# A change to a kernel

A Trainium2 kernel in raw Bass. Each change is traced through the code before it is run; then its result is given, and at the end why.

## The inputs

From the reference program:

~~~python
kernel_name = 'mk_conv_preact_d4_conv_nchw48_r2_64373b'
~~~

The reference program's inputs, by name, type and shape:

~~~text
x: float32 [4, 48, 128, 128]
L0_conv_qkv_w: float32 [144, 48, 1, 1]
L0_conv_dw_w: float32 [144, 1, 3, 3]
L0_conv_proj_w: float32 [48, 48, 1, 1]
L0_conv_temperature: float32 [1, 1, 1]
L1_conv_down_w: float32 [48, 48, 5]
L1_conv_down_b: float32 [48]
L1_conv_right_w: float32 [48, 48, 5]
L1_conv_right_b: float32 [48]
L1_conv_left_w: float32 [48, 48, 5]
L1_conv_left_b: float32 [48]
L2_conv_down_w: float32 [48, 48, 5]
L2_conv_down_b: float32 [48]
L2_conv_right_w: float32 [48, 48, 5]
L2_conv_right_b: float32 [48]
L2_conv_left_w: float32 [48, 48, 5]
L2_conv_left_b: float32 [48]
L3_conv_W1: float32 [48, 16]
L3_conv_b1: float32 [16]
L3_conv_gamma: float32 [8]
L3_conv_beta: float32 [8]
L3_conv_dw_w: float32 [8, 1, 3, 3]
L3_conv_dw_b: float32 [8]
L3_conv_pw_w: float32 [8, 8, 1, 1]
L3_conv_pw_b: float32 [8]
L3_conv_W2: float32 [8, 48]
L3_conv_b2: float32 [48]
~~~

## The kernel

This version passes the check below. Parts that the changes do not touch are left out, as marked.

~~~python
from contextlib import ExitStack
import concourse.bass as bass
from concourse import mybir
ALU = mybir.AluOpType
ACT = mybir.ActivationFunctionType
AX = mybir.AxisListType.X
F32 = mybir.dt.float32
ds = bass.ds
NB, C, H, W = 4, 48, 128, 128
HALF = 64
P = HALF + C
LO, HI = slice(0, C), slice(HALF, P)
K2, J2 = H // 2, W // 2
SUB = K2 * J2
IMG = 2 * SUB
COLS = NB * IMG
BN = 512
NSTAT = IMG // BN
GN_EPS = 1e-5
NORM_FLOOR_SQ = 1e-24
IN_ROWS = 16
IN_COLS = IN_ROWS * W
LOADS = H // IN_ROWS
BLK = 8
NBLK = K2 // BLK
ZSUB = (BLK + 2) * J2
PAIRS = 4 * NBLK
QK = 2 * C
STEPS = H - 1
PASSES = 4
CHUNK = 2048
NCH = COLS // CHUNK
PER = IMG // CHUNK
VCH = 2
V_COLS = 5120
TOK = 48
HID = 16
G = HID // 2
TCOLS = H * W * C // 128
TPAIRS = TCOLS // (2 * TOK)
GROUPS = TPAIRS // 4
GW = W + 2
WQ = 16
NQ = W // WQ
LN_EPS = 1e-5
TWO = 2
X_STATS = 1 + NB * LOADS
SLOTS = (0, 2, 5, 8, 11, 14)
N_CONST = 11
SAVES = 4
RAW_SAVED = ((32, 32 * SAVES), (64, 96))
N_GATE = 6 + 2 * G
N_SCAN_DMA = 2 + 6 * 10
N_BAND = G * 3 * 5
ATT_LINKS = 8
MLP_LINKS = 10
EARLY = 10
class Chain:
    def __init__(self, eng, sem):
        self.eng, self.sem, self.links, self.turn = eng, sem, 0, None
    def enter(self, turn, rate):
        self.turn, self.rate, self.first = turn, rate, self.links
    def leave(self, turns):
        assert self.links == self.first + self.rate, (self.links - self.first, self.rate)
        self.links, self.turn = self.first + turns * self.rate, None
    def link(self, ins):
        ins.then_inc(self.sem, 1)
        self.links += 1
        self.eng.wait_ge(self.sem, self.links if self.turn is None else self.turn * self.rate + self.links)
def build(nc, x, qkv_t, v_w, dw_t, dw_v, proj_t, temp, scan_w, scan_b,
          w1, b1, gamma, beta, gdw, gdw_b, gpw_t, gpw_b, w2, b2,
          ident_c, group_half_c, group_flat_c, saved, flat, out):
    with ExitStack() as ctx:
        def sb(name, shape):
            return ctx.enter_context(nc.sbuf_tensor(name, shape, F32))
        def sem(name):
            return ctx.enter_context(nc.semaphore(name))
# ... lines 78 to 97 left out
        image_n = image[0:P, :].rearrange("p (g n b) -> p g b n", g=2, b=2)
        def cut(at, dims, parts=128):
            n = 1
            for m in dims:
                n *= m
            v = work[0:parts, at:at + n]
            if len(dims) == 2:
                v = v.rearrange("p (a b) -> p a b", a=dims[0])
            elif len(dims) == 3:
                v = v.rearrange("p (a b c) -> p a b c", a=dims[0], b=dims[1])
            return v
        rows_in = [band[0:P, :, :].rearrange("p a b -> p (a b)")[:, 0:IN_COLS], cut(13300 - IN_COLS, [IN_COLS], P)]
        blk_z = [cut(i * 2 * ZSUB, [2 * ZSUB], P) for i in range(2)]
        blk_n = [cut((2 + i) * 2 * ZSUB, [2 * ZSUB], P) for i in range(2)]
        blk_2 = [r.rearrange("p (e s n) -> p e s n", e=2, s=2) for r in rows_in]
        at = 8 * ZSUB
        qkv_sb = cut(at, [3 * C], P)
        at += 3 * C
        qk_w = [cut(at + i * 6 * QK, [3, 2, QK], P) for i in range(2)]
        at += 12 * QK
        qk_w2 = cut(at, [2, QK], P)
        at += 2 * QK
        v_taps = cut(at, [9, P], C)
        at += 9 * P
        out_w = [cut(at + i * 3 * P, [3, P], P) for i in range(2)]
        at += 6 * P
        dw_sb = cut(at, [9, 3 * C], P)
        at += 27 * C
        gram = cut(at, [QK], QK)
        gram_d = cut(at + QK, [QK], QK)
        at += 2 * QK
        v_sb, proj_sb, logits, probs, probs_n, mix_t = (cut(at + i * C, [C], C) for i in range(6))
        ones = cut(at + 6 * C, [C], QK)
        at += 7 * C
        dwv_sb, temp_sb, col = cut(at, [9], C), cut(at + 9, [1], C), cut(at + 10, [8], QK)
        at += 18
        zero_row = cut(at, [J2], P)
        at += J2
        qk_sb = [cut(at + i * 4 * C * 2, [4 * C * 2]) for i in range(2)]
        at += 16 * C
        assert at <= 13300 - IN_COLS, at
        back = [cut(i * CHUNK, [CHUNK], P) for i in range(PER)]
        nat = [cut((PER + i) * CHUNK, [CHUNK], P) for i in range(2)]
        swap_tmp = cut((PER + 2) * CHUNK, [2, 64, 2], P)
        toks = image[:, 0:NB * TCOLS].rearrange("p (b n) -> p b n", b=NB)
        xn = image[:, NB * TCOLS:NB * TCOLS + TCOLS]
        hid = image[:, COLS - 2048:COLS]
        x_t = [cut(i * 512, [512]) for i in range(2)]
        at = 1024
        w1_sb = cut(at, [2 * HID], 97)
        at += 2 * HID
        pw_k = cut(at, [G, WQ])
        at += 128
        w2_k = cut(at, [TOK, WQ])
        at += TOK * WQ
        n_pad = cut(at, [G, GW])
        at += G * GW
        hid_t = cut(at, [2048])
        at += 2048
        dev, dev2, n_t, g_t, chm, spm = (cut(at + i * 1024, [1024]) for i in range(6))
        at += 6 * 1024
        s1, s2, s3, s4, s5 = (cut(at + i * 128, [128]) for i in range(5))
        at += 5 * 128
        assert at <= 13300, at
# ... lines 162 to 166 left out
        bank = [ctx.enter_context(nc.psum_tensor(f"bank{i}", [128, 512], F32)) for i in range(8)]
        bank_gram, bank_small, bank_wt = bank[2], bank[3], bank[4]
        bank_out = bank[5:7]
        bank_gn = bank[7]
        s_const = sem("s_const")
# ... lines 172 to 188 left out
        s_stage = sem("s_stage")
        s_pack = sem("s_pack")
        s_qk = sem("s_qk")
        s_qk_sb = sem("s_qk_sb")
# ... lines 193 to 236 left out
        def own_wait(eng, semaphore, value):
            if isinstance(value, int):
                eng.wait_ge(semaphore, value)
                return
            value = eng.compute_val(value)
            eng.wait_ge(s_gap, 2)
            eng.wait_ge(semaphore, value)
        SCANS = [(True, False, 0, False), (False, False, 0, True), (True, True, 1, False), (False, True, 2, False)]
        def line(g, along_w, at):
            return image_l[:, g, at % 2, :, at // 2, :] if along_w else image_l[:, g, at % 2, at // 2, :, :]
        def step_at(forward, n):
            return (n, n + 1) if forward else (STEPS - n, STEPS - 1 - n)
        def natural(eng, bp, q, m, a, half):
            src, lanes = (LO, HI)[half], (LO, HI)[a]
            o = nat[m % 2][lanes, :].rearrange("p (k s j q) -> p s k j q", k=BLK, s=2, j=J2)
            i0 = image_l[src, ds(bp, 1), :, ds(q * PER * BLK + m * BLK, BLK), :, a]
            i1 = back[m][src, :].rearrange("p (s k j b) -> p s k j b", s=2, k=BLK, b=2)[:, :, :, :, a]
            return eng.tensor_tensor(o[:, :, :, :, half], i0.rearrange("p g s k j -> p (g s) k j"), i1, ALU.add)
        def hidden_views(i):
            return (hid[:, i * 512:(i + 1) * 512].rearrange("p (g t c) -> p t g c", g=4, t=4),
                    bank[2 + i][:, :].rearrange("p (t g c) -> p t g c", t=4, g=4))
        TAPS = [(LO, 0, 0, 1), (LO, 1, 0, 0), (HI, 0, 0, 2), (HI, 1, 0, 1), (LO, 1, 1, 2), (HI, 0, 1, 0)]
        def conv_rows(sub):
            return [(0, 1, -1), (1, 0, 0), (2, 1, 0)] if sub == 0 else [(0, 0, 0), (1, 1, 0), (2, 0, 1)]
        @block.sync
        def _(sp):
            rows = x.rearrange("b c h w -> b c (h w)")
            sp.wait_ge(s_gap, 2)
            with sp.Fori(0, NB) as b:
                with sp.Fori(0, LOADS // 2) as q:
                    for m in range(2):
                        sp.wait_ge(s_split, b * LOADS + q * 2 + m + 1)
                        src = rows[ds(b, 1), :, ds(q * 2 * IN_COLS + m * IN_COLS, IN_COLS)]
                        sp.dma_start(rows_in[m][LO, :], src.rearrange("b c n -> (b c) n")).then_inc(s_load[m], 16)
                        src = rows[ds(b, 1), :, ds(q * 2 * IN_COLS + m * IN_COLS + 1, IN_COLS - 1)]
                        sp.dma_start(rows_in[m][HI, 0:IN_COLS - 1],
# ... lines 273 to 308 left out
            def bring(c):
                for half, rows in enumerate((LO, HI)):
                    sp.dma_start(back[c % PER][rows, :],
                                 saved[0][half, :, c * CHUNK:(c + 1) * CHUNK]).then_inc(s_back[c % PER], 16)
            def save_columns(b, c0, c1):
                for half, rows in enumerate((LO, HI)):
                    sp.dma_start(saved[1][half, :, b * IMG + c0:b * IMG + c1],
                                 image[rows, b * IMG + c0:b * IMG + c1]).then_inc(s_keep[b // 2], 16)
            for c in range(PER):
                bring(c)
            for b in range(NB - 1):
                for m in range(PER):
                    if m < VCH:
                        sp.wait_ge(s_kept_v, b * VCH + m + 1)
                    else:
                        sp.wait_ge(s_kept_p, b * (PER - VCH) + m - VCH + 1)
                    bring((b + 1) * PER + m)
# ... lines 326 to 331 left out
            sp.wait_ge(s_keep[1], 96)
            with sp.Fori(0, NB // 2) as bp:
                with sp.Fori(0, NBLK // PER) as q:
                    for m in range(PER):
                        sp.wait_ge(s_res, bp * NBLK + PER * q + (m + 1))
                        sp.wait_ge(s_res_p, bp * NBLK + PER * q + (m + 1))
                        for half, rows in enumerate((LO, HI)):
                            kept_rows = saved[1][half].rearrange("p (g s n) -> p g s n", g=2, s=2)
                            src = kept_rows[:, ds(bp, 1), :, ds(q * PER * 2 * BN + m * 2 * BN, 2 * BN)]
# ... lines 341 to 350 left out
            def residual(b):
                sp.wait_ge(s_xn, b + 1)
                sp.dma_start(toks[:, b, :].rearrange("p (c w) -> p c w", c=C), grid[b]).then_inc(s_res3[b % 2], 16)
# ... lines 354 to 366 left out
        def _(pool):
            pool_chain = Chain(pool, s_pool)
            def ms(v, value):
                pool_chain.link(nc.gpsimd.memset(v, value))
            for s, n in ((s_split, TWO), (s_qk_sb, TWO), (s_gram, TWO), (s_x1, TWO), (s_res, PER), (s_res_p, PER),
                         (s_conv, 2 * NBLK), (s_qk, 4), (s_swap, 1), (s_add, TWO), (s_flat[0], 32), (s_flat[1], 32)):
                pool.sem_inc(s, n)
            for m in range(2):
                nc.gpsimd.memset(rows_in[m][32:HALF, :], 0.0).then_inc(s_gap, 1)
            pool.wait_ge(s_gap, 2)
            for m in range(2):
                ms(blk_n[m], 0.0)
                nc.gpsimd.memset(blk_z[m], 0.0).then_inc(s_border, 1)
                pool.wait_ge(s_border, m + 1)
            ms(ones, 1.0)
            ms(zero_row, 0.0)
            ms(qk_w[0], 0.0)
            ms(qk_w[1], 0.0)
            ms(qk_w2, 0.0)
            ms(v_taps, 0.0)
            ms(out_w[0], 0.0)
            nc.gpsimd.memset(out_w[1], 0.0).then_inc(s_zero, 1)
            pool.wait_ge(s_zero, 1)
            ms(scan_bias[:, :], 0.0)
            nc.gpsimd.memset(scan_wt[:, :, :, :], 0.0).then_inc(s_scan_w, 1)
            pool.wait_ge(s_scan_w, 1)
            for g in range(2):
                pool.wait_ge(s_state[g], 1)
            for m in range(PER):
                nc.gpsimd.memset(back[m][32:HALF, :], 0.0).then_inc(s_back_gap, 1)
            pool.wait_ge(s_back_gap, PER)
            pool.wait_ge(s_const, 16 * N_CONST)
            pool.wait_ge(s_gate_w, 16 * N_GATE)
            n = 0
            for c in range(G):
                for dx in range(3):
                    for dy in range(3):
                        tap = gdw_sb[:, c * 9 + dy * 3 + dx:c * 9 + dy * 3 + dx + 1]
                        if dy:
                            pool.wait_ge(s_band, n)
                            ins = nc.gpsimd.tensor_scalar(band_tmp[dy - 1], identp[:, dy:dy + 128], tap, None, ALU.mult)
                            ins.then_inc(s_band, 1)
                            pool.wait_ge(s_band, n + 1)
                            nc.gpsimd.tensor_tensor(band[:, c * 3 + dx, :], band[:, c * 3 + dx, :], band_tmp[dy - 1],
                                                    ALU.add).then_inc(s_band, 1)
                            n += 2
                        else:
                            nc.gpsimd.tensor_scalar(band[:, c * 3 + dx, :], identp[:, 0:128], tap, None,
                                                    ALU.mult).then_inc(s_band, 1)
                            n += 1
# ... lines 417 to 419 left out
            for g in range(2):
                pool.wait_ge(s_state[g], PASSES * STEPS + 1)
            with pool.Fori(0, NB) as b:
                for m in range(VCH, PER):
                    pool.wait_ge(s_back[m], b * 32 + 32)
# ... lines 425 to 427 left out
            for g in range(2):
                pool.wait_ge(s_state[g], 2 * (PASSES * STEPS + 1))
            with pool.Fori(0, NB // 2) as bp:
                with pool.Fori(0, NBLK // PER) as q:
                    for m in range(PER):
                        pool.wait_ge(s_back[m], bp * (NBLK * 8) + q * 32 + (32 * NB + 32))
# ... lines 434 to 436 left out
            pool.wait_ge(s_flat[1], 32 + 32 * NCH // 2)
            ms(w1_sb, 0.0)
            ms(n_pad, 0.0)
            for m in range(2):
                nc.gpsimd.memset(x_t[m][96:128, :], 1.0).then_inc(s_gate_zero, 1)
# ... lines 442 to 455 left out
            for o in range(G):
                nc.gpsimd.tensor_scalar(pw_k[:, o, :], s1[:, 0:WQ], pwr_sb[:, o:o + 1], None, ALU.mult)
            for e in range(TOK):
                last = nc.gpsimd.tensor_scalar(w2_k[:, e, :], s1[:, 0:WQ], w2r_sb[:, e:e + 1], None, ALU.mult)
            last.then_inc(s_band, 1)
            with pool.Fori(0, NB // 2) as t:
                for m in range(2):
                    pool.wait_ge(s_res3[m], 16 * t + 16)
# ... lines 464 to 467 left out
        def _(act):
# ... lines 469 to 476 left out
            def split(c):
                m, b, k0 = c % 2, c // LOADS, c % LOADS * BLK
                act.wait_ge(s_load[m], 32 * (c // 2 + 1))
                src = rows_in[m].rearrange("p (k s j q) -> p s k j q", k=BLK, s=2, j=J2)[:, :, :, :, 0]
                nc.scalar.copy(image_l[:, b // 2, :, k0:k0 + BLK, :, b % 2], src).then_inc(s_split, 1)
            for c in range(LOADS):
                split(c)
            def deviation(r, c0=0, c1=NB):
                act.wait_ge(s_gn_v, 3 * r + 3)
                nc.scalar.activation(gn_std[:, c0:c1], gn_var[:, c0:c1], ACT.Sqrt).then_inc(s_gn_std, 1)
# ... lines 487 to 506 left out
            def norms(b):
                act.wait_ge(s_sm_v, 5 * b + 1)
                nc.scalar.activation(col[:, 2:3], col[:, 1:2], ACT.Sqrt).then_inc(s_sm_a, 1)
            def exponentials(b):
                act.wait_ge(s_sm_v, 5 * b + 3)
                nc.scalar.activation(probs, logits, ACT.Exp, bias=col[0:C, 5:6],
                                     accum_out=col[0:C, 6:7]).then_inc(s_sm_a, 1)
# ... lines 514 to 523 left out
            def attention(b, last=False):
                for n in range(2):
                    own_wait(act, s_conv, b * 2 * NBLK + (2 * NBLK - 2 + 2 * n))
                    own_wait(act, s_qk, b * PAIRS + (PAIRS + 4 * n))
                    stage(b + 1, n, n)
                norms(b)
                own_wait(act, s_qk, b * PAIRS + (PAIRS + 8))
                stage(b + 1, 2, 0)
                exponentials(b)
                own_wait(act, s_qk, b * PAIRS + (PAIRS + 12))
                stage(b + 1, 3, 1)
                with act.Fori(2, NBLK // 2 - 1) as h:
                    for u in range(2):
                        own_wait(act, s_qk, b * PAIRS + 8 * h + (PAIRS + 4 * u))
                        stage(b + 1, 2 * h + u, u)
                for n in range(NBLK - 2, NBLK):
                    own_wait(act, s_qk, b * PAIRS + (PAIRS + 4 * n))
                    stage(b + 1, n, n % 2)
                for n in range(2):
                    own_wait(act, s_qk, b * PAIRS + (2 * PAIRS + 4 * n))
                    stage(b, n, n)
                if last:
# ... lines 546 to 561 left out
            def normalise(layer, b, c0, c1):
                act.wait_ge(s_gn, 2 * layer + 3 + b // 2)
                act.wait_ge((s_save, s_keep)[layer][b // 2], RAW_SAVED[layer][b // 2])
                v = image_n[:, b // 2, b % 2, c0:c1]
                return nc.scalar.activation(v, v, ACT.Identity, bias=gn_shift[0:P, b:b + 1],
                                            scale=gn_scale[0:P, b:b + 1])
# ... lines 568 to 575 left out
            def exchange(along_w, i, n):
                def part(rows, s):
                    v = image_l[rows, :, s, :, ds(i, 1), :] if along_w else image_l[rows, :, s, ds(i, 1), :, :]
                    return v.rearrange("p g k j b -> p g (k j) b")
                own_wait(act, s_swap, n + 1)
                nc.scalar.copy(swap_tmp[HI], part(LO, 1)).then_inc(s_swap, 1)
                own_wait(act, s_swap, n + 2)
                nc.scalar.copy(part(LO, 1), part(HI, 0)).then_inc(s_swap, 1)
                own_wait(act, s_swap, n + 3)
                nc.scalar.copy(part(HI, 0), swap_tmp[HI]).then_inc(s_swap, 1)
            for layer in range(2):
                if layer:
# ... lines 588 to 626 left out
            def take_tokens(b, g):
                act.wait_ge(s_xt_p, b * GROUPS + (g + 1))
                nc.scalar.copy(x_t[0][0:96, :], bank[0][0:96, :]).then_inc(s_xt_a, 1)
            def gelu_twice(b):
                for i in range(4):
                    act.wait_ge(s_hid, b * GROUPS + 4 * (i + 1))
                    nc.scalar.activation(hid_t[:, i * 512:(i + 1) * 512], bank[2 + i][:, :], ACT.Gelu).then_inc(s_gelu, 1)
                act.wait_ge(s_gelu, b * 5 + 4)
                nc.scalar.activation(hid_t, hid_t, ACT.Gelu).then_inc(s_gelu, 1)
            def take_turned(b, first, dst):
                for i in range(2):
                    act.wait_ge(s_gt_p, b * 8 + (first + i))
                    nc.scalar.copy(dst[:, i * 512:(i + 1) * 512], bank[i][:, :]).then_inc(s_gt_a, 1)
            def mlp(b, more):
# ... lines 641 to 646 left out
                nc.scalar.activation(s4, s3, ACT.Sqrt).then_inc(s_ln_a, 1)
                for g in range(4, EARLY if more else 0, 2):
                    take_tokens(b + 1, g)
                act.wait_ge(s_ln, b * 2 + 2)
                nc.scalar.copy(n_pad[:, :, 1:1 + W].rearrange("p c (q w) -> p q c w", q=NQ),
                               spm.rearrange("p (q c w) -> p q c w", q=NQ, c=G)).then_inc(s_ln_a, 1)
                take_turned(b, 1, n_t)
                for g in range(EARLY, GROUPS if more else 0, 2):
                    take_tokens(b + 1, g)
                take_turned(b, 7, g_t)
# ... lines 657 to 661 left out
            gelu_twice(0)
            with act.Fori(0, NB - 1) as b:
                mlp(b, True)
            mlp(NB - 1, False)
        @block.tensor
        def _(pe):
            mm = nc.tensor.matmul
            def group_sums(r, parts, groups, c0=0, c1=NB, which=(0, 1)):
                for i in which:
                    pe.wait_ge(s_gn_v, 3 * r + 1 + i)
                    mm(bank_gn[0:parts, i * NB + c0:i * NB + c1], groups, (mean_var[:, :, 0], gn_sq[:, :])[i][0:parts, c0:c1],
                       start=True, stop=True).then_inc(s_gn_mm, 1)
            pe.wait_ge(s_const, 16 * N_CONST)
            group_sums(0, P, group_half[:, :], 0, 1)
            pe.wait_ge(s_wts, 1)
            def query_keys(stages, pairs, slots, gram_free, packed):
                def conv_pair(i):
                    n, sub, kp = i // 4, (i // 2) % 2, 2 * (i % 2)
                    if i % 4 == 0:
                        pe.wait_ge(s_stage, stages + (n + 1))
                        if packed is not None:
                            pe.wait_ge(s_pack, packed + (2 * n + 2))
                    pe.wait_ge(s_qk_sb, pairs + (i + 1))
                    for c in range(2):
                        dst = bank[i % 2][:, c * 2 * QK:(c + 1) * 2 * QK]
                        prods = [(buf, dy, s, dk) for buf in range(2) for dy, s, dk in conv_rows(sub)
                                 if packed is None or buf == 0 or dy == 2]
                        for t, (buf, dy, s, dk) in enumerate(prods):
                            o = s * ZSUB + (1 + 2 * (kp + c) + dk) * J2
                            last = mm(dst, (blk_z, blk_n)[buf][n % 2][:, o:o + 2 * J2],
                                      qk_w[buf][:, dy].rearrange("p a b -> p (a b)"),
                                      start=(t == 0), stop=(packed is None and t == len(prods) - 1))
                        for side in range(0 if packed is None else 2):
                            o = (kp + c) * 2 * J2
                            last = mm(dst[:, side * QK:(side + 1) * QK], blk_2[n % 2][:, side, sub, o:o + 2 * J2],
                                      qk_w2[:, side, :], start=False, stop=(side == 1))
                    last.then_inc(s_qk, 1)
                def gram_pair(i):
                    pe.wait_ge(s_qk_sb, pairs + (i + 1 + TWO))
                    if i == 0:
                        gram_free()
                    for c in range(4):
                        v = qk_sb[i % 2][:, c * QK:(c + 1) * QK]
                        last = mm(bank_gram[0:QK, 0:QK], v, v, start=(i == 0 and c == 0),
                                  stop=(i == PAIRS - 1 and c == 3))
                    last.then_inc(s_gram, 1)
                for i in range(PAIRS + 1):
                    if i < PAIRS:
                        conv_pair(i)
                    if i:
                        gram_pair(i - 1)
                    if i in slots:
                        slots[i]()
            def key_norms(b):
                own_wait(pe, s_sm_v, 5 * b + 2)
                mm(bank_small[0:C, 0:C], ones, gram_d[:, C:QK], start=True, stop=True).then_inc(s_sm_t, 1)
            def mixing(b):
                own_wait(pe, s_sm_v, 5 * b + 4)
                mm(bank_small[0:C, 64:64 + C], probs_n, proj_sb, start=True, stop=True).then_inc(s_sm_t, 1)
            def tap_weights(b):
                pe.wait_ge(s_sm_v, 5 * b + 5)
                for t in range(9):
                    last = mm(bank_wt[0:P, t * C:(t + 1) * C], v_taps[:, t, :], mix_t, start=True, stop=True)
                last.then_inc(s_sm_t, 1)
            def output_conv(b, stages, behind={}):
                pe.wait_ge(s_outw, b + 1)
                for n in range(NBLK):
                    pe.wait_ge(s_stage, stages + (n + 1))
                    for sub in range(2):
                        pe.wait_ge(s_x1, b * 2 * NBLK + (2 * n + sub + 1))
                        prods = [(buf, dy, s, dk) for buf in range(2) for dy, s, dk in conv_rows(sub)]
                        for t, (buf, dy, s, dk) in enumerate(prods):
                            o = s * ZSUB + (1 + dk) * J2
                            last = mm(bank_out[sub][0:P, :], out_w[buf][:, dy, :],
                                      (blk_z, blk_n)[buf][n % 2][:, o:o + BLK * J2],
                                      start=(t == 0), stop=(t == len(prods) - 1))
                        last.then_inc(s_conv, 1)
                        if (n, sub) in behind:
                            behind[n, sub]()
            query_keys(0, 0, {PAIRS - 2: lambda: group_sums(1, P, group_half[:, :], 1, NB)}, lambda: None, None)
            def next_query_keys(b):
                query_keys(b * 2 * NBLK + NBLK, b * PAIRS + PAIRS,
                           {SLOTS[2] - 1: lambda: key_norms(b), SLOTS[4] - 1: lambda: mixing(b),
                            SLOTS[5] - 1: lambda: tap_weights(b)},
                           lambda: pe.wait_ge(s_sm_v, 5 * b + 1),
                           b * 2 * NBLK)
            for b in range(NB - 2):
                next_query_keys(b)
                output_conv(b, b * 2 * NBLK + 2 * NBLK)
            next_query_keys(NB - 2)
            output_conv(NB - 2, (2 * NB - 2) * NBLK,
                        {(2, 0): lambda: key_norms(NB - 1), (5, 0): lambda: mixing(NB - 1),
                         (6, 0): lambda: tap_weights(NB - 1),
                         (6, 1): lambda: group_sums(2, P, group_half[:, :], 0, 2, (0,)),
                         (7, 1): lambda: group_sums(2, P, group_half[:, :], 0, 2, (1,))})
            output_conv(NB - 1, (2 * NB - 1) * NBLK)
            def step(layer, done, scan, n):
                forward, along_w, kind, _ = SCANS[scan]
                at, _ = step_at(forward, n)
                wt = scan_wt[:, 3 * layer + kind]
                for g in range(2):
                    pe.wait_ge(s_state[g], done + (layer * (PASSES * STEPS + 1) + 1))
                    src = line(g, along_w, at)
                    dst = bank[g][0:P, 0:2 * J2].rearrange("p (j b) -> p j b", b=2)
                    mm(dst, wt[:, 1], src, start=True, stop=False)
                    mm(dst[:, 1:J2, :], wt[:, 0], src[:, 0:J2 - 1, :], start=False, stop=False)
                    mm(dst[:, 0:J2 - 1, :], wt[:, 2], src[:, 1:J2, :], start=False, stop=True).then_inc(s_prod[g], 1)
            for layer in range(2):
                if layer:
                    group_sums(2 * layer + 2, P, group_half[:, :], 0, 2)
                group_sums(2 * layer + 3, P, group_half[:, :], 2, NB)
                pe.wait_ge(s_tail, layer + 1)
                if layer == 0:
                    pe.wait_ge(s_scan_c, 16 * N_SCAN_DMA)
                for scan in range(PASSES):
                    if scan == 2:
                        pe.wait_ge(s_swap, (2 * layer + 1) * 3 * K2 + 1)
# ... lines 779 to 782 left out
            def tokens(b, g0, g1, after=True):
                def turn_tokens(g):
                    if g >= 2:
                        pe.wait_ge((s_xt_a, s_xt_v)[g % 2], b * (GROUPS // 2) + g // 2)
                    for t in range(4):
                        o = (4 * g + t) * 2 * TOK
                        last = nc.tensor.transpose(bank[g % 2][0:2 * TOK, t * 128:(t + 1) * 128],
                                                   xn[:, o:o + 2 * TOK], ident)
                    last.then_inc(s_xt_p, 1)
                def hidden(g):
                    pe.wait_ge((s_xt_a, s_xt_v)[g % 2], b * (GROUPS // 2) + (g // 2 + 1))
                    if after and g % 8 == 0:
                        pe.wait_ge((s_hid_a, s_hid_v)[g // 8], b * 2)
                    lanes = slice(g % 4 * 2 * HID, (g % 4 + 1) * 2 * HID)
                    last = mm(bank[2 + g // 4][lanes, :], w1_sb, x_t[g % 2][0:97, :], start=True, stop=True)
                    last.then_inc(s_hid, 1)
                turn_tokens(g0)
# ... lines 800 to 803 left out
            def mlp(b, more):
# ... lines 805 to 821 left out
                for c in range(G):
                    for dx in range(3):
                        last = mm(bank[6 + c // 4][:, c % 4 * 128:(c % 4 + 1) * 128], band[:, c * 3 + dx, :],
                                  n_pad[:, c, dx:dx + W], start=(dx == 0), stop=(dx == 2))
                    if c % 4 == 3:
                        last.then_inc(s_gt_p, 1)
                for q in range(NQ):
                    if q % 4 == 0:
                        pe.wait_ge(s_gt_a, b * 4 + (q // 4 + 1))
                    last = mm(bank[q // 4][:, q % 4 * 128:(q % 4 + 1) * 128], n_t[:, q * 128:(q + 1) * 128],
                              pw_k.rearrange("p a b -> p (a b)"), start=True, stop=True)
                    if q % 4 == 3:
# ... lines 834 to 843 left out
                for f in range(2):
                    for q in range(NQ):
                        if q % 4 == 0 and f == 0:
                            pe.wait_ge(s_gt_a, b * 4 + (q // 4 + 3))
                        pe.wait_ge(s_add, b * 2 * NQ + (f * NQ + q + 1))
                        mm(bank[6 + q % 2][:, 0:TOK // 2 * WQ], g_t[:, q * 128:(q + 1) * 128],
                           w2_k[:, f * TOK // 2:(f + 1) * TOK // 2, :].rearrange("p a b -> p (a b)"),
                           start=True, stop=True).then_inc(s_proj, 1)
            pe.wait_ge(s_xn, 1)
            tokens(0, 0, GROUPS, False)
            pe.wait_ge(s_band, N_BAND + G + 1)
            with pe.Fori(0, NB - 1) as b:
                mlp(b, True)
            mlp(NB - 1, False)
        @block.vector
        def _(dve):
# ... lines 860 to 863 left out
            def take_stats(parts, b, c, src):
                dst = stat6[0:parts, ds(b, 1), ds(c * 6, 6)].rearrange("p b n -> p (b n)")
                return v.bn_stats(dst, src)
            def group_norm(r, parts, n_stat, c0=0, c1=NB, which=(0, 1, 2)):
                p, c = slice(0, parts), slice(c0, c1)
                if 0 in which:
                    for b in range(c0, c1):
                        last = v.bn_aggr(mean_var[p, b, :], stat6[p, b, 0:6 * n_stat])
                    last.then_inc(s_gn_v, 1)
                if 1 in which:
                    dve.wait_ge(s_gn_mm, 2 * r + 1)
                    link(v.tensor_copy(gn_mean[p, c], bank_gn[p, c]))
                    link(v.tensor_tensor(gn_off[p, c], mean_var[p, c, 0], gn_mean[p, c], ALU.subtract))
                    link(v.tensor_tensor(gn_sq[p, c], gn_off[p, c], gn_off[p, c], ALU.mult))
                    v.tensor_tensor(gn_sq[p, c], gn_sq[p, c], mean_var[p, c, 1], ALU.add).then_inc(s_gn_v, 1)
                if 2 in which:
                    dve.wait_ge(s_gn_mm, 2 * r + 2)
                    v.tensor_scalar(gn_var[p, c], bank_gn[p, NB + c0:NB + c1], GN_EPS, None, ALU.add).then_inc(s_gn_v, 1)
                    dve.wait_ge(s_gn_std, r + 1)
                    link(v.reciprocal(gn_scale[p, c], gn_std[p, c]))
                    v.scalar_tensor_tensor(out=gn_shift[p, c], in0=gn_mean[p, c], scalar=-1.0, in1=gn_scale[p, c],
                                           op0=ALU.mult, op1=ALU.mult).then_inc(s_gn, 1)
                    dve.wait_ge(s_gn, r + 1)
            v.memset(gn_std[:, :], 1.0)
            v.memset(gn_var[:, :], 1.0).then_inc(s_stat, 1)
            dve.wait_ge(s_const, 16 * N_CONST)
            dve.wait_ge(s_zero, 1)
            for rows, pos, buf, dx in TAPS:
                for dy in range(3):
                    v.tensor_tensor(qk_w[buf][rows, dy, pos, :], qkv_sb[rows, 0:QK], dw_sb[rows, dy * 3 + dx, 0:QK],
                                    ALU.mult)
            for side, dx in ((0, 0), (1, 2)):
                for dy, rows in enumerate((LO, HI)):
                    v.tensor_tensor(qk_w2[rows, side, :], qkv_sb[rows, 0:QK], dw_sb[rows, dy * 3 + dx, 0:QK], ALU.mult)
            for t in range(9):
                for cols in (LO, HI):
                    last = v.tensor_scalar(v_taps[:, t, cols], v_sb, dwv_sb[:, t:t + 1], None, ALU.mult)
            last.then_inc(s_wts, 1)
            def x_stats(c):
                dve.wait_ge(s_split, c + 1 + TWO)
                for s in range(2):
                    at = s * SUB + c % LOADS * BN
                    b = c // LOADS
                    last = take_stats(P, b, c % LOADS * 2 + s, image_n[:, b // 2, b % 2, at:at + BN])
                last.then_inc(s_stat, 1)
# ... lines 909 to 912 left out
            def take_pair(pairs, i):
                dve.wait_ge(s_qk, pairs + (i + 1 + 4))
                dve.wait_ge(s_gram, pairs + (i + 1))
                v.tensor_copy(qk_sb[i % 2], bank[i % 2][:, 0:4 * QK]).then_inc(s_qk_sb, 1)
            def softmax_step(b, t):
                if t == 0:
                    dve.wait_ge(s_gram, b * PAIRS + (PAIRS + TWO))
                    link(v.tensor_copy(gram, bank_gram[0:QK, 0:QK]))
                    link(v.tensor_tensor(gram_d, gram, ident[0:QK, 0:QK], ALU.mult))
                    link(v.tensor_reduce(col[:, 0:1], gram_d, AX, ALU.add))
                    v.tensor_scalar(col[:, 1:2], col[:, 0:1], NORM_FLOOR_SQ, None, ALU.max).then_inc(s_sm_v, 1)
                elif t == 1:
                    dve.wait_ge(s_sm_a, 2 * b + 1)
                    link(v.reciprocal(col[:, 3:4], col[:, 2:3]))
                    v.tensor_scalar(gram_d, ident[0:QK, 0:QK], col[:, 3:4], None, ALU.mult).then_inc(s_sm_v, 1)
                elif t == 2:
                    dve.wait_ge(s_sm_t, 3 * b + 1)
                    link(v.scalar_tensor_tensor(out=logits, in0=gram[0:C, C:QK], scalar=col[0:C, 3:4],
                                                in1=bank_small[0:C, 0:C], op0=ALU.mult, op1=ALU.mult))
                    link(v.tensor_scalar(logits, logits, temp_sb, None, ALU.mult))
                    link(v.tensor_reduce(col[0:C, 4:5], logits, AX, ALU.max))
                    v.tensor_scalar(col[0:C, 5:6], col[0:C, 4:5], -1.0, None, ALU.mult).then_inc(s_sm_v, 1)
                elif t == 3:
                    dve.wait_ge(s_sm_a, 2 * b + 2)
                    link(v.reciprocal(col[0:C, 7:8], col[0:C, 6:7]))
                    v.tensor_scalar(probs_n, probs, col[0:C, 7:8], None, ALU.mult).then_inc(s_sm_v, 1)
                elif t == 4:
                    dve.wait_ge(s_sm_t, 3 * b + 2)
                    v.tensor_copy(mix_t, bank_small[0:C, 64:64 + C]).then_inc(s_sm_v, 1)
                else:
                    dve.wait_ge(s_sm_t, 3 * b + 3)
                    taps = bank_wt[:, 0:9 * C].rearrange("p (y x c) -> p y x c", y=3, x=3)
                    for rows, pos, buf, dx in TAPS:
                        last = v.tensor_copy(out_w[buf][rows, :, (LO, HI)[pos]], taps[rows, :, dx, :])
                    last.then_inc(s_outw, 1)
            def pack(stages, n, sides=(0, 1)):
                dve.wait_ge(s_stage, stages + (n + 1))
                for side in sides:
                    src = (HI, LO)[side]
                    rows = blk_n[n % 2][src, :].rearrange("p (s n) -> p s n", s=2)
                    v.tensor_copy(blk_2[n % 2][HI, side], rows[:, :, J2:(BLK + 1) * J2])
                    v.tensor_copy(blk_2[n % 2][LO, side, 0], rows[:, 1, 0:BLK * J2])
                    last = v.tensor_copy(blk_2[n % 2][LO, side, 1], rows[:, 0, J2:(BLK + 1) * J2])
                    last.then_inc(s_pack, 1)
            def add_block(b, n, staged, between=None):
                for sub in range(2):
                    dve.wait_ge(s_conv, b * 2 * NBLK + 2 * n + (2 * NBLK + sub + 1))
                    if staged is not None:
                        dve.wait_ge(s_stage, staged)
                    dst = image_n[:, b // 2, b % 2, ds(sub * SUB + n * BN, BN)]
                    v.tensor_tensor(dst, dst, bank_out[sub][0:P, :], ALU.add).then_inc(s_x1, 1)
                    dve.wait_ge(s_x1, b * 2 * NBLK + 2 * n + (sub + 1 + TWO))
                    last = take_stats(P, b, 2 * n + sub, dst)
                    if between and sub == 0:
                        between()
                return last
            for i in range(PAIRS):
                take_pair(0, i)
                if 1 <= i <= (NB - 1) * LOADS:
                    x_stats(LOADS + i - 1)
                if i == PAIRS - 3:
                    dve.wait_ge(s_stat, X_STATS)
                    group_norm(1, P, NSTAT, 1, NB)
            pack(NBLK, 0)
            def take_all(b):
                for i in range(PAIRS):
                    take_pair(b * PAIRS + PAIRS, i)
                    if i % 4 in (1, 2) and i // 4 < NBLK - 1:
                        pack(b * 2 * NBLK + NBLK, i // 4 + 1, (i % 4 - 1,))
                    if i in SLOTS:
                        softmax_step(b, SLOTS.index(i))
            for b in range(NB - 2):
                take_all(b)
                with dve.Fori(0, NBLK - 1) as n:
                    add_block(b, n, b * 2 * NBLK + n + (2 * NBLK + 2))
                add_block(b, NBLK - 1, None, lambda: pack(b * 2 * NBLK + 3 * NBLK, 0)).then_inc(s_stat, 1)
            take_all(NB - 2)
            dve.wait_ge(s_stat, X_STATS + 2)
            for n in range(NBLK):
                last = add_block(NB - 2, n, (2 * NB - 2) * NBLK + n + 2 if n < NBLK - 1 else None)
                if n == NBLK - 1:
                    last.then_inc(s_stat, 1)
                for t in {0: (0,), 1: (1,), 2: (2,), 4: (3,), 5: (4,), 7: (5,)}.get(n, ()):
                    softmax_step(NB - 1, t)
                if n >= NBLK - 3:
                    group_norm(2, P, NSTAT, 0, 2, (n - NBLK + 3,))
            for n in range(NBLK):
                last = add_block(NB - 1, n, (2 * NB - 1) * NBLK + n + 2 if n < NBLK - 1 else None)
            last.then_inc(s_stat, 1)
            def step(layer, done, scan, n):
                forward, along_w, kind, ahead = SCANS[scan]
                _, at = step_at(forward, n)
                src = (at - 1) % H if ahead else at
                for g in range(2):
                    dve.wait_ge(s_prod[g], done + (layer * PASSES * STEPS + 1))
                    prod = bank[g][0:P, 0:2 * J2].rearrange("p (j b) -> p j b", b=2)
                    v.scalar_tensor_tensor(out=line(g, along_w, at), in0=prod,
                                           scalar=scan_bias[:, 3 * layer + kind:3 * layer + kind + 1],
                                           in1=line(g, along_w, src), op0=ALU.add, op1=ALU.add).then_inc(s_state[g], 1)
            for layer in range(2):
                if layer:
                    for pair in range(2):
                        for u in range(2 * pair, 2 * pair + 2):
                            for m in range(VCH):
                                dve.wait_ge(s_back[m], u * 32 + 32)
                                dst = image[0:P, u * IMG + m * CHUNK:u * IMG + (m + 1) * CHUNK]
                                v.tensor_tensor(dst, dst, back[m], ALU.add).then_inc(s_kept_v, 1)
                            for m in range(PER):
                                if m < VCH:
                                    dve.wait_ge(s_kept_v, VCH * u + (m + 1))
                                else:
                                    dve.wait_ge(s_kept_p, (PER - VCH) * u + (m - VCH + 1))
                                for h in range(4):
# ... lines 1026 to 1034 left out
                for b in (2, 3):
                    dve.wait_ge((s_save, s_keep)[layer][b // 2], RAW_SAVED[layer][b // 2])
                    cols = image_n[:, b // 2, b % 2, 0:V_COLS]
                    last = v.tensor_scalar(cols, cols, gn_scale[0:P, b:b + 1], gn_shift[0:P, b:b + 1],
                                           ALU.mult, ALU.add)
                last.then_inc(s_state[1], 1)
# ... lines 1041 to 1045 left out
                for g in range(2):
                    dve.wait_ge(s_state[g], (layer + 1) * (PASSES * STEPS + 1))
            with dve.Fori(0, NB // 2) as bp:
                with dve.Fori(0, NBLK // PER) as q:
                    for m in range(PER):
                        dve.wait_ge(s_back[m], bp * (NBLK * 8) + q * 32 + (32 * NB + 32))
# ... lines 1052 to 1069 left out
            def affine(b):
                v.tensor_scalar(xn, toks[:, ds(b, 1), :].rearrange("p b n -> p (b n)"), gn_scale[:, ds(b, 1)],
                                gn_shift[:, ds(b, 1)], ALU.mult, ALU.add).then_inc(s_xn, 1)
            def take_tokens(b, g):
                dve.wait_ge(s_xt_p, b * GROUPS + (g + 1))
                v.tensor_copy(x_t[1][0:96, :], bank[1][0:96, :]).then_inc(s_xt_v, 1)
# ... lines 1076 to 1148 left out
def kernel(**inputs):
# ... lines 1150 to 1179 left out
    aps = {k: nc.dram_tensor(f"in_{k}", t.shape, F32, kind="ExternalInput").ap() for k, t in arrays.items()}
    saved = [nc.dram_tensor(f"saved{i}", (2, C, COLS), F32).ap() for i in range(2)]
    flat = nc.dram_tensor("flat_rows", (NB, C * H * W), F32).ap()
    out = nc.dram_tensor("out_0", (NB, C, H, W), F32, kind="ExternalOutput").ap()
# ... lines 1184 to 1187 left out
~~~

## The check

Each version is built for the chip and then run in the instruction-level simulator with its race detector on. The run must end, and the outputs must be finite and agree with the reference within bounds. A version can fail by a data race, a semaphore race, a deadlock, NaN or inf, wrong values, a read of memory that it has not written, or a refusal by the build. The simulator fills memory that was never written with NaN and refuses most reads of bytes that still belong to an earlier tile.

## Change 1, to the kernel above

~~~diff
--- before.py
+++ after.py
@@ -121,6 +121,8 @@
         at += 9 * P
         out_w = [cut(at + i * 3 * P, [3, P], P) for i in range(2)]
         at += 6 * P
+        out_w2 = cut(at, [2, C], P)
+        at += 2 * C
         dw_sb = cut(at, [9, 3 * C], P)
         at += 27 * C
         gram = cut(at, [QK], QK)
@@ -385,6 +387,7 @@
             ms(qk_w2, 0.0)
             ms(v_taps, 0.0)
             ms(out_w[0], 0.0)
+            ms(out_w2, 0.0)
             nc.gpsimd.memset(out_w[1], 0.0).then_inc(s_zero, 1)
             pool.wait_ge(s_zero, 1)
             ms(scan_bias[:, :], 0.0)
@@ -723,18 +726,24 @@
                 for t in range(9):
                     last = mm(bank_wt[0:P, t * C:(t + 1) * C], v_taps[:, t, :], mix_t, start=True, stop=True)
                 last.then_inc(s_sm_t, 1)
-            def output_conv(b, stages, behind={}):
+            def output_conv(b, stages, packed, behind={}):
                 pe.wait_ge(s_outw, b + 1)
                 for n in range(NBLK):
                     pe.wait_ge(s_stage, stages + (n + 1))
+                    pe.wait_ge(s_pack, packed + (2 * n + 2))
                     for sub in range(2):
                         pe.wait_ge(s_x1, b * 2 * NBLK + (2 * n + sub + 1))
-                        prods = [(buf, dy, s, dk) for buf in range(2) for dy, s, dk in conv_rows(sub)]
-                        for t, (buf, dy, s, dk) in enumerate(prods):
+                        prods = []
+                        for dy, s, dk in conv_rows(sub):
                             o = s * ZSUB + (1 + dk) * J2
-                            last = mm(bank_out[sub][0:P, :], out_w[buf][:, dy, :],
-                                      (blk_z, blk_n)[buf][n % 2][:, o:o + BLK * J2],
-                                      start=(t == 0), stop=(t == len(prods) - 1))
+                            for side, cols in enumerate((LO, HI)):
+                                prods.append((cols, out_w[0][:, dy, cols], blk_z[n % 2][:, o:o + BLK * J2]))
+                        for side, cols in enumerate((LO, HI)):
+                            prods.append((cols, out_w2[:, side, :], blk_2[n % 2][:, side, sub, :]))
+                        for side, cols in enumerate((LO, HI)):
+                            prods.append((cols, out_w[1][:, 2, cols], blk_n[n % 2][:, o:o + BLK * J2]))
+                        for t, (cols, weights, data) in enumerate(prods):
+                            last = mm(bank_out[sub][cols, :], weights, data, start=(t < 2), stop=(t >= len(prods) - 2))
                         last.then_inc(s_conv, 1)
                         if (n, sub) in behind:
                             behind[n, sub]()
@@ -744,17 +753,17 @@
                            {SLOTS[2] - 1: lambda: key_norms(b), SLOTS[4] - 1: lambda: mixing(b),
                             SLOTS[5] - 1: lambda: tap_weights(b)},
                            lambda: pe.wait_ge(s_sm_v, 5 * b + 1),
-                           b * 2 * NBLK)
+                           b * 4 * NBLK)
             for b in range(NB - 2):
                 next_query_keys(b)
-                output_conv(b, b * 2 * NBLK + 2 * NBLK)
+                output_conv(b, b * 2 * NBLK + 2 * NBLK, b * 4 * NBLK + 2 * NBLK)
             next_query_keys(NB - 2)
-            output_conv(NB - 2, (2 * NB - 2) * NBLK,
+            output_conv(NB - 2, (2 * NB - 2) * NBLK, (NB - 2) * 4 * NBLK + 2 * NBLK,
                         {(2, 0): lambda: key_norms(NB - 1), (5, 0): lambda: mixing(NB - 1),
                          (6, 0): lambda: tap_weights(NB - 1),
                          (6, 1): lambda: group_sums(2, P, group_half[:, :], 0, 2, (0,)),
                          (7, 1): lambda: group_sums(2, P, group_half[:, :], 0, 2, (1,))})
-            output_conv(NB - 1, (2 * NB - 1) * NBLK)
+            output_conv(NB - 1, (2 * NB - 1) * NBLK, (NB - 1) * 4 * NBLK)
             def step(layer, done, scan, n):
                 forward, along_w, kind, _ = SCANS[scan]
                 at, _ = step_at(forward, n)
@@ -884,6 +893,8 @@
                     v.scalar_tensor_tensor(out=gn_shift[p, c], in0=gn_mean[p, c], scalar=-1.0, in1=gn_scale[p, c],
                                            op0=ALU.mult, op1=ALU.mult).then_inc(s_gn, 1)
                     dve.wait_ge(s_gn, r + 1)
+            v.memset(bank_out[0][:, :], 0.0)
+            v.memset(bank_out[1][:, :], 0.0)
             v.memset(gn_std[:, :], 1.0)
             v.memset(gn_var[:, :], 1.0).then_inc(s_stat, 1)
             dve.wait_ge(s_const, 16 * N_CONST)
@@ -943,7 +954,10 @@
                     dve.wait_ge(s_sm_t, 3 * b + 3)
                     taps = bank_wt[:, 0:9 * C].rearrange("p (y x c) -> p y x c", y=3, x=3)
                     for rows, pos, buf, dx in TAPS:
-                        last = v.tensor_copy(out_w[buf][rows, :, (LO, HI)[pos]], taps[rows, :, dx, :])
+                        v.tensor_copy(out_w[buf][rows, :, (LO, HI)[pos]], taps[rows, :, dx, :])
+                    for side, dx in ((0, 0), (1, 2)):
+                        for dy, rows in enumerate((LO, HI)):
+                            last = v.tensor_copy(out_w2[rows, side, :], taps[rows, dy, dx, :])
                     last.then_inc(s_outw, 1)
             def pack(stages, n, sides=(0, 1)):
                 dve.wait_ge(s_stage, stages + (n + 1))
@@ -979,17 +993,23 @@
                     take_pair(b * PAIRS + PAIRS, i)
                     if i % 4 in (1, 2) and i // 4 < NBLK - 1:
                         pack(b * 2 * NBLK + NBLK, i // 4 + 1, (i % 4 - 1,))
+                    if i == PAIRS - 3:
+                        pack(b * 2 * NBLK + 2 * NBLK, 0)
                     if i in SLOTS:
                         softmax_step(b, SLOTS.index(i))
             for b in range(NB - 2):
                 take_all(b)
-                with dve.Fori(0, NBLK - 1) as n:
+                for n in range(NBLK - 1):
+                    pack(b * 2 * NBLK + 2 * NBLK, n + 1)
                     add_block(b, n, b * 2 * NBLK + n + (2 * NBLK + 2))
                 add_block(b, NBLK - 1, None, lambda: pack(b * 2 * NBLK + 3 * NBLK, 0)).then_inc(s_stat, 1)
             take_all(NB - 2)
             dve.wait_ge(s_stat, X_STATS + 2)
             for n in range(NBLK):
-                last = add_block(NB - 2, n, (2 * NB - 2) * NBLK + n + 2 if n < NBLK - 1 else None)
+                if n < NBLK - 1:
+                    pack((2 * NB - 2) * NBLK, n + 1)
+                last = add_block(NB - 2, n, (2 * NB - 2) * NBLK + n + 2 if n < NBLK - 1 else None,
+                                 (lambda: pack((2 * NB - 1) * NBLK, 0)) if n == NBLK - 1 else None)
                 if n == NBLK - 1:
                     last.then_inc(s_stat, 1)
                 for t in {0: (0,), 1: (1,), 2: (2,), 4: (3,), 5: (4,), 7: (5,)}.get(n, ()):
@@ -997,6 +1017,8 @@
                 if n >= NBLK - 3:
                     group_norm(2, P, NSTAT, 0, 2, (n - NBLK + 3,))
             for n in range(NBLK):
+                if n < NBLK - 1:
+                    pack((2 * NB - 1) * NBLK, n + 1)
                 last = add_block(NB - 1, n, (2 * NB - 1) * NBLK + n + 2 if n < NBLK - 1 else None)
             last.then_inc(s_stat, 1)
             def step(layer, done, scan, n):
~~~

### Trace

1. The diff, hunk by hunk.
- `out_w2 = cut(at, [2, C], P)` adds 96 words to `work`.
- Pool gains `ms(out_w2, 0.0)`.
- `output_conv` takes `packed`, waits on `s_pack`, and issues ten matmuls per sub, split into output rows LO and HI. It reads `out_w[0]`, `out_w2`, `out_w[1][:, 2]`, `blk_z`, `blk_2` and `blk_n`.
- The PE bases for `s_pack` become `b * 4 * NBLK` and similar.
- DVE zeroes `bank_out[0]` and `bank_out[1]` (banks 5 and 6).
- Softmax step 5 fills `out_w2`.
- DVE packs output blocks too, at i = 29 and before each `add_block`. One `Fori` is unrolled.

2. Space. The words are 5120 + 144 + 1152 + 192 + 1008 + 672 = 8288. Adding 96 gives 8384, then 1296 + 192 + 336 + 18 + 64 + 768 gives 11058. The limit is 13300 - 2048 = 11252, so 194 words (776 bytes) remain. The assert holds. `out_w2` sits at 8288..8384, inside the later `nat[0]`, which is only used after the scans.

3. First writes of `out_w2`. The Pool memset covers all P rows, gap rows 48..63 included, and `ms` waits for its completion before the `s_zero` increment. DVE passes `dve.wait_ge(s_zero, 1)` before any weight write. PE reads it behind `s_outw`, whose increment now hangs on the last `out_w2` copy, with the `out_w` copies ahead of it in the FIFO. No unwritten byte is read.

4. Does `out_w2` hold the right taps? Side 0 uses dx 0, with LO rows dy 0 and HI rows dy 1. `pack` side 0 takes the HI rows of `blk_n`. It puts the same row into `blk_2[HI]` and the row above into `blk_2[LO]`: for sub 0, s=1 from offset 0 (k-1); for sub 1, s=0 from J2 (same k). These match dy 1 and dy 0. TAPS says (HI, 0, 1, 0): HI rows, output pos 0, buffer 1, dx 0. Side 0 goes to `cols` LO, as required. Side 1 is dx 2, source LO, output HI, matching (LO, 1, 1, 2).

5. The dy 2 part of the neighbour buffer. `out_w[1][:, 2, cols]` uses `o` left by the loop, whose last entry is (2, 1, 0) for sub 0 and (2, 0, 1) for sub 1. Both are dy 2 entries, so `o` is correct: sub 0 gives 640 + 64 = 704, sub 1 gives 128. With `out_w[0]` at all three dy, every tap is counted once.

6. Is the accumulation correct? There are 6 + 2 + 2 = 10 products. t = 0 (LO) and t = 1 (HI) start; t = 8 and 9 stop. LO writes partitions 0..47, HI writes 64..111. The Trainium skill, in "PSUM — Partial Sum Buffer", says a start clears bits for the bank in the 32-partition quadrants written, and that groups in different quadrants of one bank are independent. LO touches quadrants 0 and 1, HI 2 and 3, so neither clears the other. M = 48 starts at 0 and at 64, both valid column positions, and N = 512 fp32 fills one bank. `s_conv` rides on the last matmul; "TensorE: Matmul & The Clock Gate" states that matmuls complete in program order.

7. Gap partitions 48..63 of the banks. `add_block` still reads `bank_out[sub][0:P, :]`, but no matmul names those rows now. Is NaN read? `v.memset(bank_out[0][:, :], 0.0)` and its twin write fp32 zeros to all 128 rows, and a matmul leaves the data of inactive partitions untouched. The gap adds 0. PE's first write of these banks is behind `s_outw`, incremented by DVE much later in its FIFO. `add_block` reads many instructions and several semaphore waits after the memset. The question closes without NaN.

8. Gap rows of the moving operand. `rows_in[m][32:HALF]` was zeroed before the loads, which rewrite only 0..47 and 64..111. `pack` writes LO and HI only. Rows 48..63 of `blk_2` are zero.

9. Counting `s_pack`. `pack(NBLK, 0)` gives 2. In `take_all(0)`, i%4 of 1 and 2 with i//4 below 7 gives 14 more, so 16. At i = 29 an output pack gives 18; the seven in the loop reach 32; the one in block 7 for the next query gives 34. PE query b=0 wants 2..16, output b=0 wants 16+2..32, query b=1 starts at 32+2. For b = 2: query 64..80, output 80..96; its block 7 packs stage 56, giving 98; output(3) wants 96+2..112, served by the last loop. All agree.

10. Stage arguments. The i = 29 pack waits for `s_stage` at b*16+17, and PE's output block 0 wants the same. For b = 2, 3*16 = 48 = (2*NB-2)*NBLK. The final image uses 56 on both sides.

11. Overwriting `blk_2` under PE. At i = 29, buffer 0 was read by query block 6 (pairs 24..27); `take_pair(29)` waited for 30 pairs. Buffer 1 is written by pack(1) after `take_pair(31)`, so query block 7 is done. A middle trip, n = 3: pack(4) writes buffer 0, read by output block 2, and `add_block(2)` waited for both its convs. Last: the `between` pack in block 7 writes buffer 0, whose block 6 was already added; image 3's pack(1) follows the wait on block 7 sub 1. Nothing overlaps.

12. Overwriting `blk_n` under `pack`. Does staging of block n+2 race the new DVE read? Staging into a buffer waits for the conv that used it, and PE now waits for `s_pack` at packed + 2n + 2 before that conv. For query blocks 0 and 1 of the next image the `s_conv` waits in `attention` serve likewise (b=1: 30 - 16 = 14 convs, blocks 0..6). The chain pack, PE, `s_conv`, ACT is complete. The body of `stage` is left out.

13. New cycles? The i = 29 pack needs the output stage of block 0, which ACT makes after `s_qk` reaches b*32+64, i.e. 28 pairs of this query; PE has done 30. ACT's softmax work before it depends on slots up to 8. pack(n+1) before `add_block(b, n)` waits on stage n+1, exactly what `add_block` waited for before its add. Staging n+1 needs conv n-1, already done.

14. Another new order: image 2, n = 7, where `pack((2 * NB - 1) * NBLK, 0)` waits for `s_stage` 57 before softmax step 5 and the last part of `group_norm(2, ...)`. If ACT ran `deviation(2)` before that stage, a cycle would arise. The buffer itself is free once conv block 6 is done. The ACT lines that order the two are left out, so no cycle can be shown.

15. Later owners of `blk_2`. Pool writes `band` only after both `s_state` reach 1; `s_state[1]` follows the normalising of images 2 and 3, after the last conv. `swap_tmp` and `nat` in `work` come later still. The rewrite of `out_w2` in step 5 follows the previous output's last `s_conv` wait in every case.

16. The unrolled loop passes integers to `ds` and `wait_ge`, as the final loops already do. It contains no `link`.

17. Weighing. No printed line yields a fault. The riskiest new access is the read of gap rows 48..63 in banks 5 and 6, closed by the two `v.memset(bank_out...)` lines; the remaining doubt is the hidden ACT order in step 14. The forecast is a pass.

Verdict before the run: it passes the check (chance of passing: 82 in 100).

### Result

The version passed the check. It also gave the right result on a Trainium2 chip.

## Why change 1 passed

A near version read memory that it had not written, or went out of bounds:

~~~text
RuntimeError: Attempt to read data for psum tensor bank5 (id: 6) accessed memory that's partially uninitialized
~~~

From that version to this one:

~~~diff
--- before.py
+++ after.py
@@ -894,4 +894,6 @@
                                            op0=ALU.mult, op1=ALU.mult).then_inc(s_gn, 1)
                     dve.wait_ge(s_gn, r + 1)
+            v.memset(bank_out[0][:, :], 0.0)
+            v.memset(bank_out[1][:, :], 0.0)
             v.memset(gn_std[:, :], 1.0)
             v.memset(gn_var[:, :], 1.0).then_inc(s_stat, 1)
~~~

The new `output_conv` writes bank 5 and bank 6 in two column pieces, `bank_out[sub][cols, :]` with `cols` LO (0..47) and HI (64..111). The old matmul wrote `bank_out[sub][0:P, :]`, all 112 rows, so the gap rows 48..63 were written every time. `add_block` still reads `bank_out[sub][0:P, :]`, gap included. What keeps it right is `v.memset(bank_out[0][:, :], 0.0)` and its twin at the head of the DVE stream: every row is written as fp32, and the gap then adds 0.

The near version differs only by these two lines. Its message names bank5, which is `bank_out[0]`, as "partially uninitialized"; the reader is likely the `add` in `add_block`, since the message names no instruction.

The deciding rule comes from the code and the message: a VectorE read of a PSUM tensor may cover only rows that something wrote. The PSUM page adds that a matmul leaves data on inactive partitions untouched, even where it sets their bits, so the zeros survive all the `output_conv` groups. LO and HI touch different quadrant pairs, so neither `start` clears the other's bits.

The trace in hindsight. Step 7 decided it: it asked about the gap rows and closed them with the two memsets, which the near version's message confirms. Two side numbers are false. Step 9, "query 64..80, output 80..96": the values waited for are 66..80 and 82..96. Step 13, "depends on slots up to 8": `exponentials` waits for `5 * b + 3`, met by softmax step 2 in slot 5. Step 1, "before each `add_block`", is too wide: the new packs stand before blocks 0..6 only, and block 7 has its pack, if any, through `between`. None of these changes a conclusion. Steps 12 and 13 rested partly on the left-out body of `stage`, and step 14 on left-out ACT lines; the completed run settles that the order feared in step 14 is not there.

To carry over. When a matmul over a whole row range is split into column pieces that skip gap rows, check every reader that still takes the full range, and find the line that writes the gap in PSUM before the first such read.
